# A change to a kernel

A Trainium2 kernel in raw Bass. Each change is traced through the code before it is run; then its result is given, and at the end why.

## The inputs

The reference program's inputs, by name, type and shape:

~~~text
L0_attn_x: float32 [16, 512, 256]
L0_attn_Wqkv: float32 [256, 768]
L0_attn_Wout: float32 [256, 256]
L0_ffn_Wr: float32 [8, 256]
L0_ffn_br: float32 [8]
L0_ffn_Wl1: float32 [8, 256, 1024]
L0_ffn_bl1: float32 [8, 1024]
L0_ffn_Wl2: float32 [8, 512, 256]
L0_ffn_bl2: float32 [8, 256]
L0_ffn_biases_N: float32 [8]
L1_attn_Wq: float32 [256, 256]
L1_attn_bq: float32 [256]
L1_attn_Wk: float32 [256, 256]
L1_attn_bk: float32 [256]
L1_attn_Wv: float32 [256, 256]
L1_attn_bv: float32 [256]
L1_attn_Wo: float32 [256, 256]
L1_attn_bo: float32 [256]
L1_ffn_weight: float32 [256, 256]
~~~

## The kernel

This version passes the check below. Parts that the changes do not touch are left out, as marked.

~~~python
import numpy as np
import concourse.bass as bass
from concourse import mybir
from contextlib import ExitStack
F32 = mybir.dt.float32
F32R = mybir.dt.float32r
BF16 = mybir.dt.bfloat16
I32 = mybir.dt.int32
ALU = mybir.AluOpType
ACT = mybir.ActivationFunctionType
AX = mybir.AxisListType
B, T, D = 16, 512, 256
P = 128
NT = T // P
KC = D // P
H, DH = 16, 16
HG = 4
NG = H // HG
NE, FF = 8, 512
EPS = 1e-5
WINDOW = 128
MASKED = -1e30
STORED = (((0, 3), (0, 2), (0, 1)), ((0, 1), (0, 1), (0, 1), (1, 1), (1, 1), (2, 1)))
STORED_AT = ((0, 3, 5), (0, 1, 2, 3, 4, 5))
NR = 6
VW = DH + 1
RING = 4
ROWS = NR * DH
AUG = ROWS + 2
class Seq:
    def __init__(self, pair, c):
        self.pair, self.c = pair, c
    def __add__(self, n):
        return Seq(self.pair, self.c + n)
    @property
    def slot(self):
        return self.c % 2
    def index(self):
        return self.c if self.pair is None else self.pair * 2 + self.c
    def count(self, per_seq, n=0):
        rest = self.c * per_seq + n
        return max(rest, 0) if self.pair is None else self.pair * (2 * per_seq) + rest
    def slot_count(self, per_use):
        rest = (self.c // 2 + 1) * per_use
        return max(rest, 0) if self.pair is None else self.pair * per_use + rest
def fresh(engine):
    engine.get_value_cache().nocache = True
def bank_steps(first, width):
    out = []
    for b in range(NT):
        w = width(b)
        per = 512 // w
        out += [(b, h, per, first(b), w) for h in range(0, HG, per)]
    return out
def merged(lists):
    out = []
    for items in lists:
        out += items
    return [step for _, _, step in sorted((pos, n, step) for n, (pos, step) in enumerate(out))]
def counted(order, kinds):
    return {st: n for n, st in enumerate(st for st in order if st[0] in kinds)}
held = {}
def attention(nc, name, *args):
    held["attention"] = (name,) + args
def pipeline(nc, name, x_in, x_out, w_all, w_out, tables, biases, window, scale, consts, routed, mixed, ternary_w):
    ident_d, identb_d, masks_d = consts
    if window:
        s_steps = bank_steps(lambda b: max(0, b - 1) * P, lambda b: min(2, b + 1) * P)
        t_steps = bank_steps(lambda b: b * P, lambda b: min(2, NT - b) * P)
    else:
        s_steps = bank_steps(lambda b: 0, lambda b: (b + 1) * P)
        t_steps = bank_steps(lambda b: b * P, lambda b: (NT - b) * P)
    NSG = len(s_steps)
    NS = NSG * NG
    p_width = [w for b, h, per, q0, w in t_steps if h == 0]
    NTAB = tables.shape[0]
    parts_d = nc.dram_tensor(f"{name}_parts_dram", [2, 2, NR, 2, P, T], BF16, kind="Internal").ap()
    def main_steps(i):
        units = [(g, b) for g in range(NG) for b in range(NT)]
        t_of = {b: [k for k, st in enumerate(t_steps) if st[0] == b] for b in range(NT)}
        def scores(u):
            return [(t_steps[k][2] * t_steps[k][4] + 256, ("T", i, u[0], k)) for k in t_of[u[1]]]
        timed = scores(units[0])
        for n, u in enumerate(units):
            nxt = scores(units[n + 1]) if n + 1 < len(units) else []
            timed += nxt[:1] + [(4 * p_width[u[1]], ("PV", i) + u)] + nxt[1:]
        total, at, out = sum(c for c, _ in timed), 0, []
        for c, st in timed:
            out.append(((at + c / 2) / total, st))
            at += c
        return out
    def turn(i):
        s, m, o = i + 1, i + 2, i - 1
        out = []
        if 0 <= i < B:
            out += [(0.05, ("minus", i, 1, 0)), (0.205, ("minus", i, 1, 1))]
            main = main_steps(i)
            out += main
            done = {st[2]: pos for pos, st in main if st[0] == "PV" and st[3] == NT - 1}
            for g in range(NG):
                out.append((done[g] + 0.001, ("sums", i, g)))
                if g < NG - 1:
                    out += [(done[g] + 0.035, ("flip", i, g)), (done[g] + 0.055, ("scale", i, g))]
        if 0 <= o < B:
            out += [(0.02, ("flip", o, NG - 1)), (0.04, ("scale", o, NG - 1)), (0.065, ("back", o, 0)),
                    (0.08, ("back", o, 1)), (0.10, ("out", o, 0)), (0.12, ("out", o, 1)), (0.13, ("add", o, 0)),
                    (0.145, ("add", o, 1))]
            if routed:
                out += [(0.16 + 0.02 * t, ("stats2", o, t)) for t in range(NT)] + [(0.235, ("aggr2", o))]
            else:
                out += [(0.155 + 0.015 * t, ("stats2", o, t)) for t in range(NT)] + [(0.21, ("aggr2", o))]
            if routed:
                out += [(0.28 + 0.02 * t, ("norm2", o, t)) for t in range(NT)]
                out += [(0.15, ("y", o)), (0.50, ("turn2", o, 0)), (0.52, ("turn2", o, 1)), (0.58, ("score", o)),
                        (0.66, ("exp2", o)), (0.79, ("place", o))]
                out += [(0.615 + 0.0175 * k, ("gates", o, k)) for k in range(20)]
            else:
                out += [(0.235 + 0.015 * t, ("norm2", o, t)) for t in range(NT)]
                out += [(0.31, ("turn2", o, 0)), (0.325, ("turn2", o, 1)), (0.37, ("last", o, 0)), (0.385, ("last", o, 1)),
                        (0.40, ("final", o, 0)), (0.415, ("final", o, 1)), (0.42, ("y", o))]
        if routed and 0 <= i - 2 < B:
            out += [(0.115 + 0.014 * k, ("scatter", i - 2, k)) for k in range(2 * NT)]
        if 0 <= s < B:
            lo, hi = 0.03, 0.97
            out += [(lo + (hi - lo) * (k + 0.5) / NS, ("S", s, k // NSG, k % NSG)) for k in range(NS)]
            out += [(0.01, ("v", s)), (0.035, ("vcopy", s, 0)), (0.055, ("vcopy", s, 1)), (0.54, ("minus", s, 0, 0)), (0.68, ("minus", s, 0, 1))]
        for n, at in ((m, -0.5),) * (m == 0) + ((m + 1, 0.55 if routed else 0.435),) * (0 <= m + 1 < B):
            out.append((at, ("load", n)))
            if mixed:
                for t in range(NT):
                    out += [(at - 0.165 + 0.025 * t, ("gather", n, 0, t)), (at + 0.125 + 0.02 * t, ("mix", n, 0, t)),
                            (at + 0.135 + 0.025 * t, ("gather", n, 1, t)), (at + 0.285 + 0.02 * t, ("mix", n, 1, t)),
                            (at + 0.365 + 0.02 * t, ("stats", n, t))]
                out.append((at + 0.465, ("aggr", n)))
            else:
                out += [(at + 0.25 + 0.02 * t, ("stats", n, t)) for t in range(NT)] + [(at + 0.33, ("aggr", n))]
        if biases and 0 <= m < B:
            out.append((0.50, ("shift", m)))
        if 0 <= m < B:
            out += [(0.03 + 0.02 * t, ("norm", m, t)) for t in range(NT)]
            out += [(0.18 if mixed else 0.20, ("turn", m, 0)), (0.195 if mixed else 0.215, ("turn", m, 1))]
            for a in range(2):
                p = 0.24 + 0.19 * a if mixed else 0.27 + 0.13 * a
                out += [(p, ("project", m, a)), (p + 0.04, ("rope", m, a, 0)), (p + 0.065, ("rope", m, a, 1)),
                        (p + 0.15, ("part", m, a, 0)), (p + 0.21, ("part", m, a, 1)), (p + 0.27, ("store", m, a))]
            out += [(0.70 + 0.04 * g, ("stack", m, g)) for g in range(NG - 1)] + [(1.0, ("stack", m, NG - 1))]
        return out
    order = []
    for i in range(-2, B + 2):
        order += merged([turn(i)])
    bank_use = counted([st for st in order if not (st[0] in ("turn", "out", "turn2", "last") and st[2])],
                       ("v", "turn", "project", "out", "turn2", "score", "last"))
    flip_use = counted([st for st in order if st[0] != "minus" or st[3]], ("flip", "back", "minus"))
    ctx = ExitStack()
    with ctx:
        def sb(n, shape, dt=F32):
            return ctx.enter_context(nc.sbuf_tensor(f"{name}_{n}", shape, dt))
        semaphores = []
        def give_back():
            nc.clear_and_free_semaphores(semaphores)
            nc.all_engine_barrier()
        ctx.callback(give_back)
        def sem(n):
            semaphores.append(nc.alloc_semaphore(name=f"{name}_{n}"))
            return semaphores[-1]
        bank = [ctx.enter_context(nc.psum_tensor(f"{name}_bank{i}", [P, 512], F32)) for i in range(8)]
        WB, SB_, TB_, PVB, TRB = bank[0:2], bank[2:4], bank[4:6], bank[6], bank[7]
# ... lines 168 to 194 left out
        qk = sb("qk", [P, 2, 2, T])
        parts = sb("parts", [P, 2, 3, 2, T], BF16)
        qst = [sb(f"qst{i}", [AUG, H, T], BF16) for i in range(2)]
        kst = [sb(f"kst{i}", [AUG, H, T], BF16) for i in range(2)]
        va = [sb(f"va{i}", [P, NT, H * VW + 32 - VW]) for i in range(2)]
        nmax = sb("nmax", [P, NT, H])
        nparts = [sb(f"nparts{i}", [P, NT, 2, H // 2], BF16) for i in range(2)]
        nmt = [sb(f"nmt{i}", [H, T], BF16) for i in range(2)]
        pr = [sb(f"pr{b}", [P, HG, p_width[b]]) for b in range(NT)]
        ou = sb("ou", [P, T])
        rec = [sb(f"rec{i}", [P, NT, HG]) for i in range(2)]
        on = sb("on", [P, NT, D])
        ot = sb("ot", [P, KC, T])
# ... lines 208 to 211 left out
            before = sb("before", [P, P], BF16)
# ... lines 213 to 246 left out
        for h in range(H):
            loads.append((wo[(h % 8) * DH:(h % 8 + 1) * DH, h // 8, :],
                          w_out[(h % HG) * 32:(h % HG) * 32 + DH, h // HG, :]))
        if routed:
            loads += [(below[:, :, :], below_d.partition_broadcast(P)), (before[:, :], before_d),
# ... lines 252 to 263 left out
        with nc.Block() as block:
            @block.sync
            def _(sp):
                sp.dma_start(w_raw, w_all).then_inc(w_loaded, 16)
                for dst, src in loads:
                    sp.dma_start(dst, src).then_inc(const_loaded, 16)
                sp.wait_ge(const_loaded, 16 * len(loads))
            @block.gpsimd
            def _(pool):
                nc.gpsimd.memset(power[:, :], -0.5)
                if not window:
                    nc.gpsimd.memset(smask[:, 0:T - P], 0.0)
                for i in range(2):
                    nc.gpsimd.memset(va[i][:, :, :], 0.0).then_inc(fills, 1)
                pool.wait_ge(fills, 2)
                for i in range(2):
                    nc.gpsimd.memset(va[i][:, :, 0:H * VW].rearrange("p t (h d) -> p t h d", h=H)[:, :, :, DH:DH + 1],
                                     1.0).then_inc(fills, 1)
                pool.wait_ge(fills, 4)
            @block.scalar
            def _(act):
                act.wait_ge(w_loaded, 16)
                nc.scalar.copy(wh[:, :, :], w_raw).then_inc(wh_done, 1)
            @block.vector
            def _(dve):
                for i in range(2):
                    nc.vector.memset(kst[i][ROWS:AUG, :, :], 1.0)
                if routed:
                    nc.vector.memset(ones[:, :], 1.0)
# ... lines 293 to 299 left out
                if biases:
                    dve.wait_ge(const_loaded, 16 * len(loads))
                    for c in range(KC):
                        last = nc.vector.tensor_copy(bvc[:, c, 1:P], bvc[:, c, 0:1].broadcast_to([P, P - 1]))
# ... lines 304 to 307 left out
                if mixed:
                    nc.vector.memset(all_ones, 1.0)
                    nc.vector.tensor_reduce(rowsum, tw, AX.XY, ALU.add, apply_absolute_value=True).then_inc(tern_step, 1)
                    dve.wait_ge(tern_step, 2)
                    nc.vector.tensor_scalar(factor[:, :], WB[1][:, 0:1], 1.0 / (D * D), EPS, ALU.mult, ALU.max)\
                        .then_inc(tern_step, 1)
                    dve.wait_ge(tern_step, 3)
                    nc.vector.reciprocal(inverse, factor[:, :]).then_inc(tern_step, 1)
                    dve.wait_ge(tern_step, 4)
                    nc.vector.tensor_scalar(tq, tw, inverse, None, ALU.mult).then_inc(tern_step, 1)
                    dve.wait_ge(tern_step, 5)
                    magic = 1.5 * 2.0 ** 23
                    nc.vector.tensor_scalar(tw, tq, magic, None, ALU.add).then_inc(tern_step, 1)
                    dve.wait_ge(tern_step, 6)
                    nc.vector.tensor_scalar(tq, tw, magic, -1.0, ALU.subtract, ALU.max).then_inc(tern_step, 1)
                    dve.wait_ge(tern_step, 7)
                    nc.vector.tensor_scalar(tern[:, :, :], tq, 1.0, None, ALU.min).then_inc(tern_step, 1)
                    dve.wait_ge(tern_step, 8)
            if biases:
                @block.tensor
                def _(pe):
                    pe.wait_ge(bias_step, 1)
                    for c in range(KC):
                        last = nc.tensor.matmul(WB[0][:, 0:D], bvc[:, c, :], wo[:, c, :], start=(c == 0),
                                                stop=(c == KC - 1))
                    last.then_inc(bias_step, 1)
                    pe.wait_ge(tern_step, 1)
                    nc.tensor.matmul(WB[1][:, 0:1], all_ones, rowsum, start=True, stop=True).then_inc(tern_step, 1)
        x_loaded = [sem(f"x_loaded{i}") for i in range(RING)]
        parts_stored = [sem(f"parts_stored{i}") for i in range(2)]
        stack_loaded = [[sem(f"stack_loaded{i}{g}") for g in range(NG)] for i in range(2)]
        nmax_loaded = [[sem(f"nmax_loaded{i}{half}") for half in range(2)] for i in range(2)]
        y_stored = [sem(f"y_stored{i}") for i in range(RING)]
        stats_done, stats2_done = sem("stats_done"), sem("stats2_done")
        var_done, var2_done = sem("var_done"), sem("var2_done")
        ve_done, ve2_done = sem("ve_done"), sem("ve2_done")
        rstd_done, rstd2_done = sem("rstd_done"), sem("rstd2_done")
        shift_done, shift2_done = sem("shift_done"), sem("shift2_done")
        xn_done, xn2_done = sem("xn_done"), sem("xn2_done")
        shifted = sem("shifted")
        exped = sem("exped")
        chosen_done = sem("chosen_done")
        gates_step = sem("gates_step")
        rows_done = sem("rows_done")
        scattered = [sem(f"scattered{i}") for i in range(2)]
        gathered = [sem(f"gathered{t}") for t in range(NT)]
        mixed_in = sem("mixed_in")
        bank_full = [sem(f"bank_full{n}") for n in range(2)]
        bank_free = [sem(f"bank_free{n}") for n in range(2)]
        xh_done = sem("xh_done")
        xl_done = sem("xl_done")
        qk_rotated = sem("qk_rotated")
# ... lines 360 to 365 left out
        nhigh_done = sem("nhigh_done")
        nparts_done = sem("nparts_done")
        t_done = sem("t_done")
        exp_done = sem("exp_done")
        pv_done = sem("pv_done")
        pv_copied = sem("pv_copied")
        flip_full = sem("flip_full")
        flip_free = sem("flip_free")
        rec_done = sem("rec_done")
        res_done = sem("res_done")
        block = ctx.enter_context(nc.Block())
        @block.sync
        def _(sp):
            for st in order:
                if st[0] == "load":
                    m = st[1]
                    if m >= RING:
                        sp.wait_ge(y_stored[m % RING], 16 * (m // RING))
                        sp.wait_ge(xn2_done, NT * (m - RING + 1))
                    sp.dma_start(xt[m % RING][:, :, :], x_in[m].rearrange("(t p) d -> p t d", p=P))\
                        .then_inc(x_loaded[m % RING], 16)
                elif st[0] == "store":
                    m, a = st[1:]
                    sp.wait_ge(part2_done, 2 * m + a + 1)
                    for r, (p0, np_) in enumerate(STORED[a]):
                        src = parts[:, a, p0:p0 + np_]
                        dst = parts_d[m % 2, a, STORED_AT[a][r]:STORED_AT[a][r] + np_]
                        sp.dma_start(dst.rearrange("r b p n -> p (r b) n"), src.rearrange("p r b n -> p (r b) n"))\
                            .then_inc(parts_stored[a], 16)
                elif st[0] == "stack":
                    m, g = st[1:]
                    if g == 0:
                        for a in range(2):
                            sp.wait_ge(parts_stored[a], 16 * len(STORED[a]) * (m + 1))
                    sp.wait_ge(t_done, max(0, (m - 2) * NS + (g + 1) * NSG))
                    for a, dst in enumerate((qst, kst)):
                        rows = parts_d[m % 2, a].rearrange("r b p n -> (r b p) n").rearrange("(d h) n -> d h n", h=H)
                        sp.dma_start(dst[m % 2][0:ROWS, g * HG:(g + 1) * HG, :], rows[:, g * HG:(g + 1) * HG, :])\
                            .then_inc(stack_loaded[m % 2][g], 16)
                elif st[0] == "minus" and st[3] == 1:
                    s, half = st[1:3]
                    sp.wait_ge(flip_free, flip_use[st] + 1)
                    sp.dma_start(qst[s % 2][ROWS:AUG, half * H // 2:(half + 1) * H // 2, :], nmt[half][:, :])\
                        .then_inc(nmax_loaded[s % 2][half], 16)
                elif st[0] == "y":
                    o = st[1]
                    for n in range(2):
                        sp.wait_ge(bank_free[n], bank_use["out" if routed else "last", o, 0] + 1)
                    sp.dma_start(x_out[o].rearrange("(t p) d -> p t d", p=P), xt[o % RING][:, :, :])\
                        .then_inc(y_stored[o % RING], 16)
            for i in range(RING):
                sp.wait_ge(y_stored[i], 16 * (B // RING))
        @block.gpsimd
        def _(pool):
            for st in order:
                if st[0] == "aggr":
                    m = st[1]
                    pool.wait_ge(var_done, m + 1)
                    pool.wait_ge(xn_done, NT * m)
                    nc.gpsimd.tensor_scalar_mul(lean[:, :], mv[:, :, 0], -1.0)
# ... lines 426 to 441 left out
                elif st[0] == "scatter":
                    r, k, t = st[1], st[2] // NT, st[2] % NT
                    pool.wait_ge(rows_done, r + 1)
                    pool.indirect_dma_start(
                        xs, bass.IndirectOffsetOnAxis(ap=row[r % 2][:, k, t:t + 1], axis=0),
                        rn[r % 2][:, t, :], None).then_inc(scattered[r % 2], 16)
                elif st[0] == "gather":
                    m, k, t = st[1:]
                    pool.wait_ge(mixed_in, max(0, NT * (2 * m + k - 1) + t + 1))
                    pool.indirect_dma_start(
                        yg[:, t, :], None, ys,
                        bass.IndirectOffsetOnAxis(ap=yrow[:, k, m * NT + t:m * NT + t + 1], axis=0))\
                        .then_inc(gathered[t], 16)
                elif st[0] == "rope" and st[3] == 1:
                    m, a = st[1:3]
                    at = 2 * m + a
                    pool.wait_ge(bank_free[1], bank_use["project", m, a] + 1)
                    pool.wait_ge(part2_done, max(0, at - 1))
                    nc.gpsimd.tensor_tensor(qk[:, a, 0, :], rt[:, 0, :], rt[:, 1, :], ALU.subtract)
                    nc.gpsimd.tensor_tensor(qk[:, a, 1, :], rt[:, 2, :], rt[:, 3, :], ALU.add).then_inc(qk_rotated, 1)
                elif st[0] == "part":
                    m, a, p = st[1:]
                    at = 2 * m + a
                    if p == 0:
                        pool.wait_ge(part0_done, at + 1)
                        nc.gpsimd.tensor_tensor(qk[:, a], qk[:, a], parts[:, a, 0], ALU.subtract)\
                            .then_inc(rest1_done, 1)
                    else:
                        pool.wait_ge(part1_done, at + 1)
                        nc.gpsimd.tensor_tensor(parts[:, a, 2], qk[:, a], parts[:, a, 1], ALU.subtract)\
                            .then_inc(part2_done, 1)
                elif st[0] == "shift":
# ... lines 474 to 482 left out
        def _(act):
            for st in order:
# ... lines 485 to 494 left out
                elif st[0] == "norm2":
                    o, t = st[1:]
                    if t == 0:
# ... lines 498 to 502 left out
                        else:
                            act.wait_ge(bank_full[1], bank_use["turn", min(o + 3, B - 1), 0] + 1)
                    dst = rn[o % 2] if routed else xn
                    nc.scalar.activation(dst[:, t, :], xt[o % RING][:, t, :], ACT.Identity,
                                         bias=shift2[:, t:t + 1], scale=rstd2[:, t:t + 1]).then_inc(xn2_done, 1)
                elif st[0] == "turn2":
                    o, c = st[1:]
                    act.wait_ge(bank_full[c], bank_use["turn2", o, 0] + 1)
                    act.wait_ge(bank_full[1], bank_use["out", o, 0] + 1)
                    nc.scalar.copy(ot[:, c, :], WB[c][:, :]).then_inc(bank_free[c], 1)
                elif st[0] == "exp2":
                    r = st[1]
                    act.wait_ge(shifted, r + 1)
                    nc.scalar.activation(ex[:, :, :], sc[:, :, :], ACT.Exp).then_inc(exped, 1)
                elif st[0] == "turn":
                    m, c = st[1:]
                    act.wait_ge(bank_full[c], bank_use["turn", m, 0] + 1)
                    if m:
                        act.wait_ge(bank_full[1], bank_use["v", m - 1] + 1)
                    nc.scalar.copy(xh[:, c, :], WB[c][:, :]).then_inc(xh_done, 1)
                elif st[0] == "part":
                    m, a, p = st[1:]
                    at = 2 * m + a
                    if p == 0:
                        act.wait_ge(qk_rotated, at + 1)
                        act.wait_ge(parts_stored[a], 16 * len(STORED[a]) * m)
                        nc.scalar.copy(parts[:, a, 0], qk[:, a]).then_inc(part0_done, 1)
                    else:
                        act.wait_ge(rest1_done, at + 1)
                        nc.scalar.copy(parts[:, a, 1], qk[:, a]).then_inc(part1_done, 1)
                elif st[0] == "vcopy":
                    s, n = st[1:]
                    if n == 0:
                        act.wait_ge(pv_done, max(0, s - 1) * NG * NT)
                    act.wait_ge(bank_full[n], bank_use["v", s] + 1)
                    nc.scalar.copy(va[s % 2][:, 2 * n:2 * n + 2, 0:H * VW]
                                   .rearrange("p t (h d) -> p t h d", h=H)[:, :, :, 0:DH],
                                   WB[n][:, :].rearrange("p (t h d) -> p t h d", t=2, h=H)).then_inc(bank_free[n], 1)
                elif st[0] == "minus" and st[3] == 1:
                    s, half = st[1:3]
                    act.wait_ge(flip_full, flip_use[st] + 1)
                    if s:
                        act.wait_ge(nmax_loaded[(s - 1) % 2][half], 16 * ((s - 1) // 2 + 1))
                    nc.scalar.copy(nmt[half][:, :], TRB[0:H, 0:T // 2].bitcast(BF16)).then_inc(flip_free, 1)
                elif st[0] == "T":
                    i, g, k = st[1:]
                    b, h, per, q0, w = t_steps[k]
                    at = i * NS + g * NSG + k
                    act.wait_ge(t_done, at + 1)
                    if h == 0:
                        act.wait_ge(pv_done, max(0, i * NG * NT + (g - 1) * NT + b + 1))
                    nc.scalar.activation(pr[b][:, h:h + per, :],
                                         TB_[at % 2][:, 0:per * w].rearrange("p (h w) -> p h w", h=per),
                                         ACT.Exp, scale=scale).then_inc(exp_done, 1)
                elif st[0] == "sums":
                    i, g = st[1:]
                    at = i * NG + g
                    act.wait_ge(pv_done, i * NG * NT + (g + 1) * NT)
                    if at >= 1:
                        act.wait_ge(flip_full, flip_use["flip", (at - 1) // NG, (at - 1) % NG] + 1)
                    nc.scalar.copy(ou[:, :], PVB[:, :]).then_inc(pv_copied, 1)
                elif st[0] == "back":
# ... lines 565 to 571 left out
        def _(dve):
            GATES = 18
            def by_token(v):
                return v.unsqueeze(2).broadcast_to([P, NT, NE])
            def over(v, axis):
                return v.unsqueeze(axis).broadcast_to([P, NT, NE, NE])
            def choices(v):
                return v.unsqueeze(1).broadcast_to([P, 2, NT, NE])
            for st in order:
# ... lines 581 to 624 left out
                elif st[0] == "gates":
# ... lines 626 to 631 left out
                    elif k == 1:
                        dve.wait_ge(bank_free[0], bank_use["score", r] + 1)
                        nc.vector.tensor_tensor(bs[:, :, :], sc[:, :, :],
                                                bnb[:, :].unsqueeze(1).broadcast_to([P, NT, NE]), ALU.add)
                        nc.vector.tensor_reduce(red[:, 0, :], sc[:, :, :], AX.X, ALU.max).then_inc(gates_step, 1)
                    elif k == 2:
                        dve.wait_ge(gates_step, GATES * r + 1)
# ... lines 639 to 649 left out
                    elif k == 5:
                        dve.wait_ge(gates_step, GATES * r + 3)
                        nc.vector.tensor_tensor(gt[:, :, :, :], ge[:, :, :, :], gt[:, :, :, :], ALU.max)\
                            .then_inc(gates_step, 1)
                    elif k == 6:
# ... lines 655 to 742 left out
                elif st[0] == "S":
                    s, g, n = st[1:]
                    qb, h, per, _, w = s_steps[n]
                    at = s * NS + g * NSG + n
                    dve.wait_ge(s_done, at + 1)
                    if g in (0, 2) and n == 0:
                        dve.wait_ge(nparts_done, max(0, 2 * s + g // 2 - 1))
                    for j in range(per):
                        hh = g * HG + h + j
                        last = nc.vector.tensor_tensor_reduce(
                            junk[:, at % 2, j * w:(j + 1) * w], SB_[at % 2][:, j * w:(j + 1) * w], smask[:, T - w:T], scale=-1.0, scalar=3e38,
                            op0=ALU.add, op1=ALU.min, accum_out=nmax[:, qb, hh:hh + 1])
                    last.then_inc(max_done, 1)
                elif st[0] == "minus" and st[3] == 0:
                    s, half = st[1:3]
                    dve.wait_ge(max_done, s * NS + (half + 1) * (NS // 2))
                    if s:
                        dve.wait_ge(flip_full, flip_use["minus", s - 1, half, 1] + 1)
                    heads = nmax[:, :, half * H // 2:(half + 1) * H // 2]
                    nc.vector.tensor_copy(nparts[half][:, :, 0, :], heads).then_inc(nhigh_done, 1)
# ... lines 763 to 765 left out
                elif st[0] == "scale":
                    i, g = st[1:]
                    at = i * NG + g
                    by_head = TRB[:, :].rearrange("p (t j r) -> p t j r", t=NT, j=HG)
                    dve.wait_ge(flip_full, flip_use["flip", i, g] + 1)
                    nc.vector.reciprocal(rec[g % 2][:, :, :], by_head[:, :, :, DH]).then_inc(rec_done, 1)
                    dve.wait_ge(rec_done, at + 1)
                    if g == 0 and i:
                        dve.wait_ge(flip_full, flip_use["back", i - 1, 1] + 1)
                    nc.vector.tensor_tensor(
                        on[:, :, g * HG * DH:(g + 1) * HG * DH].rearrange("p t (j d) -> p t j d", d=DH),
                        by_head[:, :, :, 0:DH], rec[g % 2][:, :, :].unsqueeze(3).broadcast_to([P, NT, HG, DH]),
                        ALU.mult).then_inc(flip_free, 1)
                elif st[0] == "add":
# ... lines 780 to 790 left out
        def _(pe):
            def product(out, lhs, rhs, n):
                k = 0
                for c in range(KC):
                    for l, r in ((0, 0), (1, 0), (0, 1)):
                        last = nc.tensor.matmul(out, lhs[l](c), rhs[r](c), start=(k == 0), stop=(k == 3 * KC - 1))
                        k += 1
                return last
            def mask_it(out, rhs):
                return nc.tensor.matmul(out, identb[:, :], rhs, start=False, stop=True, skip_group_check=True)
            for st in order:
# ... lines 802 to 809 left out
                elif st[0] == "turn2":
                    o, c = st[1:]
                    pe.wait_ge(xn2_done, NT * (o + 1))
                    pe.wait_ge(bank_free[c], bank_use["turn2", o, 0])
                    src = rn[o % 2] if routed else xn
                    for t in range(NT):
                        last = nc.tensor.transpose(WB[c][:, t * P:(t + 1) * P], src[:, t, c * P:(c + 1) * P],
                                                   ident[:, :])
                    last.then_inc(bank_full[c], 1)
# ... lines 819 to 848 left out
                    m, a = st[1:]
                    for n in range(2):
                        col = (2 * a + n) * P
                        pe.wait_ge(bank_free[n], bank_use[st])
                        if a == 0:
                            pe.wait_ge(bank_free[1], bank_use[st])
                        product(WB[n][:, :], [lambda c: wh[:, c, col:col + P], lambda c: wl[:, c, col:col + P]],
                                [lambda c: xh[:, c, :], lambda c: xl[:, c, :]], T).then_inc(bank_full[n], 1)
                elif st[0] == "v":
                    s = st[1]
                    for n in range(2):
                        pe.wait_ge(bank_free[n], bank_use[st])
                        for t in range(2 * n, 2 * n + 2):
                            last = product(WB[n][:, (t % 2) * D:(t % 2 + 1) * D],
                                           [lambda c: xh[:, c, t * P:(t + 1) * P], lambda c: xl[:, c, t * P:(t + 1) * P]],
                                           [lambda c: wh[:, c, 2 * D:], lambda c: wl[:, c, 2 * D:]], D)
                        last.then_inc(bank_full[n], 1)
                elif st[0] == "S":
                    s, g, n = st[1:]
                    qb, h, per, k0, w = s_steps[n]
                    at = s * NS + g * NSG + n
                    if n == 0:
                        pe.wait_ge(stack_loaded[s % 2][g], 32 * (s // 2 + 1))
                    pe.wait_ge(max_done, max(0, at - 1))
                    out = SB_[at % 2]
                    q, k = qst[s % 2], kst[s % 2]
                    for j in range(per):
                        hh = g * HG + h + j
                        last = nc.tensor.matmul(out[:, j * w:(j + 1) * w], q[0:ROWS, hh, qb * P:(qb + 1) * P],
                                                k[0:ROWS, hh, k0:k0 + w], start=True, stop=True)
                    last.then_inc(s_done, 1)
                elif st[0] == "minus" and st[3] == 1:
                    s, half = st[1:3]
                    pe.wait_ge(nparts_done, 2 * s + half + 1)
                    pe.wait_ge(flip_free, flip_use[st])
                    for t in range(NT):
                        last = nc.tensor.transpose(TRB[0:H, t * P // 2:(t + 1) * P // 2].bitcast(BF16),
                                                   nparts[half][:, t].rearrange("p r h -> p (r h)"), identb[:, :])
                    last.then_inc(flip_full, 1)
                elif st[0] == "T":
                    i, g, n = st[1:]
                    b, h, per, q0, w = t_steps[n]
                    at = i * NS + g * NSG + n
                    if n == 0 and g in (0, 2):
                        pe.wait_ge(nmax_loaded[i % 2][g // 2], 16 * (i // 2 + 1))
                    pe.wait_ge(exp_done, max(0, at - 1))
                    q, k = qst[i % 2], kst[i % 2]
                    out = TB_[at % 2]
                    for j in range(per):
                        hh = g * HG + h + j
                        nc.tensor.matmul(out[:, j * w:(j + 1) * w], k[0:AUG, hh, b * P:(b + 1) * P],
                                         q[0:AUG, hh, q0:q0 + w], start=(j == 0), stop=False, skip_group_check=True)
                    if window:
                        mask_it(out[:, 0:per * w], mask[:, 0 if w > P else 1, :]).then_inc(t_done, 1)
                    else:
                        mask_it(out[:, 0:per * w].rearrange("p (h w) -> p h w", h=per)[:, :, 0:P],
                                mask[:, 1, 0:per * P].rearrange("p (h w) -> p h w", h=per)).then_inc(t_done, 1)
                elif st[0] == "PV":
                    i, g, b = st[1:]
                    if b == 0:
                        pe.wait_ge(pv_copied, i * NG + g)
                    if (g, b) == (0, 0):
                        for n in range(2):
                            pe.wait_ge(bank_free[n], bank_use["v", i] + 1)
                    n = max(k for k, step in enumerate(t_steps) if step[0] == b)
                    _, _, _, q0, w = t_steps[n]
                    pe.wait_ge(exp_done, i * NS + g * NSG + n + 1)
                    for j in range(HG):
                        last = nc.tensor.matmul(PVB[32 * j:32 * (j + 1), q0:q0 + w], va[i % 2][:, b, (g * HG + j) * VW:(g * HG + j) * VW + 32],
                                                pr[b][:, j, :], start=(b == 0), stop=(b == NT - 1), skip_group_check=True)
                    last.then_inc(pv_done, 1)
                elif st[0] == "flip":
                    i, g = st[1:]
                    pe.wait_ge(pv_copied, i * NG + g + 1)
                    pe.wait_ge(flip_free, flip_use[st])
                    for t in range(NT):
# ... lines 925 to 942 left out
TILE = T
REGION = B * T + TILE
TILES = ((2 * B * T + NE * (TILE - 1)) // TILE + 1) // 2 * 2
FC = FF // P
def turns_of_two(fori, step, count):
    step(None, Seq(None, 0))
    step(Seq(None, 0), Seq(None, 1))
    step(Seq(None, 1), Seq(None, 2))
    with fori(1, count // 2 - 1) as pair:
        for c in range(2):
            step(Seq(pair, c), Seq(pair, c + 1))
    step(Seq(None, count - 2), Seq(None, count - 1))
    step(Seq(None, count - 1), None)
def route(nc, x_in, xs, wr_d, br_d, bn_d, below_d, before_d, ident_d, choice):
    pipeline(nc, *held["attention"], (xs, wr_d, br_d, bn_d, below_d, before_d, choice), None, None)
def experts(nc, xs, ys, w1_d, b1_d, w2_d, b2_d, starts_d, ident_d, choice, yrow):
    gate, place, expert, taken = choice
    gate_d = nc.dram_tensor("gate_dram", [P, 2, B * NT], F32, kind="Internal").ap()
    yrow_d = nc.dram_tensor("yrow_dram", [P, 2, B * NT], I32, kind="Internal").ap()
    held["choice"] = (gate_d, yrow_d)
    ctx = ExitStack()
    with ctx:
        def sb(n, shape, dt=F32):
            return ctx.enter_context(nc.sbuf_tensor(f"e_{n}", shape, dt))
        def sem(n):
            return ctx.enter_context(nc.semaphore(f"e_{n}"))
        bank = [ctx.enter_context(nc.psum_tensor(f"e_bank{i}", [P, 512], F32)) for i in range(8)]
        AB, BB, YB, TB = bank[0:2], bank[2:4], bank[4:6], bank[6:8]
        NW = KC * 2 * FF + FC * D
        ident = sb("ident", [P, P])
        zeros = sb("zeros", [P, NT, D])
        tab = sb("tab", [1, 2, TILES], I32)
        rows = sb("rows", [1, NE], I32)
        w_raw = [sb(f"w_raw{i}", [P, NW]) for i in range(2)]
        wh = [sb(f"wh{i}", [P, NW], F32R) for i in range(2)]
# ... lines 978 to 988 left out
        def first(w):
            return w[:, 0:KC * 2 * FF].rearrange("p (c n) -> p c n", c=KC)
        def second(w):
            return w[:, KC * 2 * FF:].rearrange("p (c n) -> p c n", c=FC)
# ... lines 993 to 1010 left out
        with ExitStack() as inner:
            def tmp(n, shape, dt=F32):
                return inner.enter_context(nc.sbuf_tensor(f"e_{n}", shape, dt))
            NJ, PLAN = B * T // TILE, 23
# ... lines 1015 to 1033 left out
            with nc.Block() as block:
                @block.sync
                def _(sp):
                    sp.dma_start(ident[:, :], ident_d).then_inc(const_loaded, 16)
                    sp.dma_start(starts[:, :], starts_d.partition_broadcast(P)).then_inc(const_loaded, 16)
                    sp.wait_ge(plan_done, 1)
                    for e in range(NE):
                        n = sp.value_load(rows[0:1, e:e + 1], min_val=0, max_val=B * T)
                        sp.dma_start(xs[bass.ds(n + e * REGION, TILE), :].rearrange("(t p) d -> p t d", p=P),
                                     zeros[:, :, :]).then_inc(padded, 16)
                    sp.dma_start(gate_d, gate[:, :, :]).then_inc(padded, 16)
                    sp.wait_ge(plan_step, PLAN)
                    sp.dma_start(yrow_d, yrow[:, :, :]).then_inc(padded, 16)
                    sp.wait_ge(padded, 16 * (NE + 2))
                @block.vector
                def _(dve):
                    done = [0]
                    def then(instruction):
                        done[0] += 1
                        instruction.then_inc(plan_step, 1)
                        dve.wait_ge(plan_step, done[0])
                    def by_expert(v, n):
                        return v.unsqueeze(2).broadcast_to([P, n, NE])
                    def experts_of(v, n):
                        return v.unsqueeze(1).broadcast_to([P, n, NE])
# ... lines 1059 to 1079 left out
                    nc.vector.tensor_copy(tab[:, 1, :], at[0:1, :])
                    nc.vector.tensor_copy(rows[:, :], taken[0:1, :]).then_inc(plan_done, 1)
                    for k in range(2):
                        then(nc.vector.tensor_tensor(same[:, k], experts_of(numbers, B * NT),
# ... lines 1084 to 1091 left out
        with nc.Block() as block:
# ... lines 1093 to 1114 left out
            def _(pool):
                def store(s):
                    pool.wait_ge(y_done, s.count(2, 2))
                    pool.sem_inc(carrier, 1)
                    pool.dma_start(ys[bass.ds(s.index() * TILE, TILE), :].rearrange("(t p) d -> p t d", p=P),
                                   yt[:, :, :]).then_inc(y_stored, 16)
                def step(s, m):
                    fresh(pool)
                    if m:
                        for n, part in enumerate((first, second)):
                            pool.wait_ge(wh_done, m.count(2, n + 1))
                            nc.gpsimd.tensor_tensor(part(wl[m.slot]), part(w_raw[m.slot]),
                                                    part(wh[m.slot]).bitcast(F32), ALU.subtract).then_inc(wl_done, 1)
                    if s and not (isinstance(s.index(), int) and s.index() == 0):
                        store(s + -1)
                    if s and not m:
                        store(s)
# ... lines 1132 to 1134 left out
            def _(act):
                def step(s, m):
                    fresh(act)
                    for f in range(FC):
# ... lines 1139 to 1151 left out
                        if m and f in (0, 2):
# ... lines 1153 to 1156 left out
                            else:
                                act.wait_ge(y_projected, (m + -1).count(2))
                            nc.scalar.copy(part(wh[m.slot]), part(w_raw[m.slot])).then_inc(wh_done, 1)
                turns_of_two(act.Fori, step, TILES)
            @block.vector
            def _(dve):
                def outputs(s):
                    dve.wait_ge(y_stored, s.count(16))
                    for n in range(2):
                        dve.wait_ge(y_projected, s.count(2, n + 1))
                        nc.vector.tensor_tensor(yt[:, 2 * n:2 * n + 2, :],
                                                YB[n][:, :].rearrange("p (t d) -> p t d", t=2),
                                                b2[s.slot][:, :].unsqueeze(1).broadcast_to([P, 2, D]), ALU.add)\
                            .then_inc(y_done, 1)
# ... lines 1171 to 1192 left out
            def _(pe):
                def hidden(s, f):
                    pe.wait_ge(silu_done, s.count(FC, max(0, f - 1)))
                    pe.wait_ge(gf_done, s.count(FC, max(0, f - 1)))
                    for out, col in ((AB[f % 2], f * P), (BB[f % 2], FF + f * P)):
                        p = 0
                        for kc in range(KC):
                            for w, x in ((wh, xh), (wl, xh), (wh, xl)):
                                last = nc.tensor.matmul(out[:, :], first(w[s.slot])[:, kc, col:col + P],
                                                        x[s.slot][:, kc, :], start=(p == 0), stop=(p == 3 * KC - 1))
                                p += 1
                    last.then_inc(ab_done, 1)
# ... lines 1205 to 1240 left out
def combine(nc, x_in, x_out, ys, gate, yrow):
    held["mixed"] = (x_in, ys)
def ternary(nc, x_in, x_out, w_d, ident_d):
    name, _, _, w_all, w_out, tables, biases, window, scale, consts = held["attention"]
    x1, ys = held["mixed"]
    pipeline(nc, name, x1, x_out, w_all, w_out, tables, biases, window, scale, consts, None,
             (ys,) + held["choice"], w_d)
def rotary_tables():
    theta = (1.0 / 10000.0 ** (np.arange(DH // 2, dtype=np.float32) / np.float32(DH // 2))).astype(np.float32)
    f = np.arange(T, dtype=np.float32)[:, None] * theta[None, :]
    return np.stack([np.repeat(g(f).T, H, axis=0) for g in (np.cos, np.sin)]).astype(np.float32)
# ... lines 1252 to 1265 left out
def masks():
    r, c = np.arange(P)[:, None], np.arange(P)[None, :]
    lower = np.where(c <= r, 0.0, MASKED)
    before = np.where(c > r, 0.0, MASKED)
    return np.stack([np.tile(m, (1, 512 // m.shape[1])) for m in (
        np.concatenate([before, lower], 1), lower,
        np.concatenate([lower.T, before.T], 1), lower.T)], 1).astype(mybir.dt.np(BF16))
def chunked(w):
    return np.ascontiguousarray(w.reshape(KC, P, -1).transpose(1, 0, 2))
def kernel(**inputs):
# ... lines 1276 to 1281 left out
    def padded_out(w):
        out = np.zeros((NG, HG, 32, D), np.float32)
        out[:, :, :DH] = w.reshape(NG, HG, DH, D)
        return np.ascontiguousarray(out.reshape(NG, P, D).transpose(1, 0, 2))
# ... lines 1286 to 1309 left out
    d = {k: nc.dram_tensor(f"in_{k}", v.shape, mybir.dt.from_np(v.dtype), kind="ExternalInput").ap()
         for k, v in arrays.items()}
    out = nc.dram_tensor("out", [B, T, D], F32, kind="ExternalOutput").ap()
    x1, x2, x3 = (nc.dram_tensor(n, [B, T, D], F32, kind="Internal").ap() for n in ("x1", "x2", "x3"))
    consts = (d["ident"], d["identb"], d["masks"])
    attention(nc, "a0", d["x"], x1, d["w0"], d["wo0"], d["tab0"], None, True, DH ** -0.5, consts)
    xs = nc.dram_tensor("xs", [NE * REGION, D], F32, kind="Internal").ap()
    ys = nc.dram_tensor("ys", [TILES * TILE, D], F32, kind="Internal").ap()
    with ExitStack() as ctx:
        gate, place, expert = (ctx.enter_context(nc.sbuf_tensor(n, [P, 2, B * NT], F32))
                               for n in ("gate", "place", "expert"))
        taken = ctx.enter_context(nc.sbuf_tensor("taken", [P, NE], F32))
        yrow = ctx.enter_context(nc.sbuf_tensor("yrow", [P, 2, B * NT], I32))
# ... lines 1323 to 1332 left out
~~~

## The check

Each version is built for the chip and then run in the instruction-level simulator with its race detector on. The run must end, and the outputs must be finite and agree with the reference within bounds. A version can fail by a data race, a semaphore race, a deadlock, NaN or inf, wrong values, a read of memory that it has not written, or a refusal by the build. The simulator fills memory that was never written with NaN and refuses most reads of bytes that still belong to an earlier tile.

## Change 1, to the kernel above

~~~diff
--- before.py
+++ after.py
@@ -74,7 +74,6 @@
     NS = NSG * NG
     p_width = [w for b, h, per, q0, w in t_steps if h == 0]
     NTAB = tables.shape[0]
-    parts_d = nc.dram_tensor(f"{name}_parts_dram", [2, 2, NR, 2, P, T], BF16, kind="Internal").ap()
     def main_steps(i):
         units = [(g, b) for g in range(NG) for b in range(NT)]
         t_of = {b: [k for k, st in enumerate(t_steps) if st[0] == b] for b in range(NT)}
@@ -121,7 +120,7 @@
         if routed and 0 <= i - 2 < B:
             out += [(0.115 + 0.014 * k, ("scatter", i - 2, k)) for k in range(2 * NT)]
         if 0 <= s < B:
-            lo, hi = 0.03, 0.97
+            lo, hi = 0.20, 0.98
             out += [(lo + (hi - lo) * (k + 0.5) / NS, ("S", s, k // NSG, k % NSG)) for k in range(NS)]
             out += [(0.01, ("v", s)), (0.035, ("vcopy", s, 0)), (0.055, ("vcopy", s, 1)), (0.54, ("minus", s, 0, 0)), (0.68, ("minus", s, 0, 1))]
         for n, at in ((m, -0.5),) * (m == 0) + ((m + 1, 0.55 if routed else 0.435),) * (0 <= m + 1 < B):
@@ -142,8 +141,7 @@
             for a in range(2):
                 p = 0.24 + 0.19 * a if mixed else 0.27 + 0.13 * a
                 out += [(p, ("project", m, a)), (p + 0.04, ("rope", m, a, 0)), (p + 0.065, ("rope", m, a, 1)),
-                        (p + 0.15, ("part", m, a, 0)), (p + 0.21, ("part", m, a, 1)), (p + 0.27, ("store", m, a))]
-            out += [(0.70 + 0.04 * g, ("stack", m, g)) for g in range(NG - 1)] + [(1.0, ("stack", m, NG - 1))]
+                        (p + 0.15, ("part", m, a, 0)), (p + 0.21, ("part", m, a, 1)), (0.995 + 0.001 * a, ("stack", m, a))]
         return out
     order = []
     for i in range(-2, B + 2):
@@ -334,8 +332,7 @@
                     pe.wait_ge(tern_step, 1)
                     nc.tensor.matmul(WB[1][:, 0:1], all_ones, rowsum, start=True, stop=True).then_inc(tern_step, 1)
         x_loaded = [sem(f"x_loaded{i}") for i in range(RING)]
-        parts_stored = [sem(f"parts_stored{i}") for i in range(2)]
-        stack_loaded = [[sem(f"stack_loaded{i}{g}") for g in range(NG)] for i in range(2)]
+        stack_loaded = [sem(f"stack_loaded{i}") for i in range(2)]
         nmax_loaded = [[sem(f"nmax_loaded{i}{half}") for half in range(2)] for i in range(2)]
         y_stored = [sem(f"y_stored{i}") for i in range(RING)]
         stats_done, stats2_done = sem("stats_done"), sem("stats2_done")
@@ -384,24 +381,17 @@
                         sp.wait_ge(xn2_done, NT * (m - RING + 1))
                     sp.dma_start(xt[m % RING][:, :, :], x_in[m].rearrange("(t p) d -> p t d", p=P))\
                         .then_inc(x_loaded[m % RING], 16)
-                elif st[0] == "store":
+                elif st[0] == "stack":
                     m, a = st[1:]
                     sp.wait_ge(part2_done, 2 * m + a + 1)
+                    sp.wait_ge(t_done, max(0, (m - 1) * NS))
+                    dst = (qst, kst)[a][m % 2]
                     for r, (p0, np_) in enumerate(STORED[a]):
-                        src = parts[:, a, p0:p0 + np_]
-                        dst = parts_d[m % 2, a, STORED_AT[a][r]:STORED_AT[a][r] + np_]
-                        sp.dma_start(dst.rearrange("r b p n -> p (r b) n"), src.rearrange("p r b n -> p (r b) n"))\
-                            .then_inc(parts_stored[a], 16)
-                elif st[0] == "stack":
-                    m, g = st[1:]
-                    if g == 0:
-                        for a in range(2):
-                            sp.wait_ge(parts_stored[a], 16 * len(STORED[a]) * (m + 1))
-                    sp.wait_ge(t_done, max(0, (m - 2) * NS + (g + 1) * NSG))
-                    for a, dst in enumerate((qst, kst)):
-                        rows = parts_d[m % 2, a].rearrange("r b p n -> (r b p) n").rearrange("(d h) n -> d h n", h=H)
-                        sp.dma_start(dst[m % 2][0:ROWS, g * HG:(g + 1) * HG, :], rows[:, g * HG:(g + 1) * HG, :])\
-                            .then_inc(stack_loaded[m % 2][g], 16)
+                        for p in range(np_):
+                            for b in range(2):
+                                at = ((STORED_AT[a][r] + p) * 2 + b) * (DH // 2)
+                                sp.dma_start(dst[at:at + DH // 2, :, :], parts[:, a, p0 + p, b, :])\
+                                    .then_inc(stack_loaded[m % 2], 16)
                 elif st[0] == "minus" and st[3] == 1:
                     s, half = st[1:3]
                     sp.wait_ge(flip_free, flip_use[st] + 1)
@@ -525,7 +515,8 @@
                     at = 2 * m + a
                     if p == 0:
                         act.wait_ge(qk_rotated, at + 1)
-                        act.wait_ge(parts_stored[a], 16 * len(STORED[a]) * m)
+                        if m:
+                            act.wait_ge(stack_loaded[(m - 1) % 2], 16 * 4 * NR * ((m - 1) // 2 + 1))
                         nc.scalar.copy(parts[:, a, 0], qk[:, a]).then_inc(part0_done, 1)
                     else:
                         act.wait_ge(rest1_done, at + 1)
@@ -867,8 +858,8 @@
                     s, g, n = st[1:]
                     qb, h, per, k0, w = s_steps[n]
                     at = s * NS + g * NSG + n
-                    if n == 0:
-                        pe.wait_ge(stack_loaded[s % 2][g], 32 * (s // 2 + 1))
+                    if (g, n) == (0, 0):
+                        pe.wait_ge(stack_loaded[s % 2], 16 * 4 * NR * (s // 2 + 1))
                     pe.wait_ge(max_done, max(0, at - 1))
                     out = SB_[at % 2]
                     q, k = qst[s % 2], kst[s % 2]
~~~

### Trace

1. Hunks in order.
- `parts_d`, the DRAM bounce buffer, is deleted.
- The S placement changes from `lo, hi = 0.03, 0.97` to `0.20, 0.98`. This moves every ("S", s, g, n) in the shared `order` list, which PE and DVE walk.
- The "store" and four per-group "stack" entries become one ("stack", m, a) at 0.995 + 0.001·a.
- `parts_stored` goes, and `stack_loaded` becomes one semaphore per slot.
- The SP branches become direct SBUF-to-SBUF DMAs from `parts` to `qst`/`kst`.
- The ACT "part" wait moves from `parts_stored` to `stack_loaded`.
- The PE "S" wait becomes one wait at (g, n) == (0, 0).

2. DRAM bounce removal: do the rows still land in the same place? The old path flattened [r, b, p] and split it as (d h) with h = 16, so element (r, b, p) went to row d = (2r+b)·8 + p//16, head p%16. The new code has `at = ((STORED_AT[a][r] + p) * 2 + b) * (DH // 2)` with DH//2 = 8, and writes `dst[at:at + DH // 2, :, :]`, which is [8, 16, 512], from [128, 512]. Walking partitions in order puts p at row at + p//16, head p%16. The two agree. The last block has row 5, b = 1: at = 88, ending at 96 = ROWS, so rows 96 and 97 (the maximum and ones rows) are not touched.

3. Are the two sides legal? The destination steps partitions only in dim 0, and the later dims stay inside the partition row (16·512 elements), which is what the Trainium skill's SBUF page requires. The source steps partitions in dim 0 too. Unequal shapes with equal counts (65,536 elements each) also occur in the retained `minus` DMA, [2, 8, T] from [16, T]. Both sides are BF16, so there is no cast on the SP queue.

4. Counts. For a = 0, STORED gives 3+2+1 = 6 rows; for a = 1 it gives six entries of 1. Times two values of b that is 12 DMAs per a and 24 per sequence, 16·24 = 384 = 16·4·NR. PE waits 384·(s//2+1) and ACT waits 384·((m-1)//2+1). For s = 0 that is 384, for s = 3 it is 768. Both waits are for the full total on a slot's semaphore. Could increments of the next use of the slot mix in? Stack m+2 is held by `sp.wait_ge(t_done, max(0, (m - 1) * NS))`, that is, after all T of m, which follow S of m and its wait on 384. That closes the mixing.

5. Overwrite of `qst`/`kst`. Stack m writes slot m%2, last read by T of m-2. The wait (m-1)·NS counts all T steps through m-2. The S reads of m-2 are earlier: T's `nmax_loaded` wait for group 2 needs half 1, which needs max_done at (m-2)·NS + NS. So both readers are finished.

6. Overwrite of `parts`. ACT's part 0 of m waits for the whole of stack m-1. Parts 1 and 2 follow through `rest1_done` and `part1_done`. The reader is therefore finished before each write. SP's read waits `part2_done` 2m+a+1, which is after the part 0 and part 1 writes by its own chain.

7. SP order. Stack m sits at 0.995 of turn m-2 and waits for all T of that turn's sequence. T of group 2 needs the half-1 "minus" DMA at 0.205 of the same turn, which is ahead on SP. The stack does not block that DMA.

8. Now the S positions. S step k sits at 0.20 + 0.78·(k+0.5)/NS. The attention arguments are `tables, None, True`, so window is True. s_steps: b = 0 has w = 128 and per = 4, one step; b = 1, 2, 3 have w = 256 and per = 2, two steps each. NSG = 7, NS = 28. The unchanged entry is `("minus", s, 0, 0)` at 0.54, and `merged` sorts by position.

9. Question: does DVE reach that minus before it has produced the S results it waits for? DVE executes
`dve.wait_ge(max_done, s * NS + (half + 1) * (NS // 2))`
so half 0 of s = 0 needs max_done ≥ 14. `max_done` is raised once per S step by DVE itself: `last.then_inc(max_done, 1)`. By position:
- k = 11: 0.20 + 0.78·11.5/28 = 0.5204, before 0.54.
- k = 12: 0.20 + 0.78·12.5/28 = 0.5482, after 0.54.
- k = 13: 0.5761, after 0.54.

Only k = 0..11 precede it, so max_done is 12 when DVE stops at a wait for 14. The increments 13 and 14 come from DVE instructions further down the same stream, behind that wait. Under the old values k = 13 sat at 0.03 + 0.94·13.5/28 = 0.4832, ahead of 0.54, so the wait was satisfiable.

10. Could anyone else raise `max_done`? The printed increment is only in DVE's S branch. `counted` does not reorder `order`, and the engines are handed `order` in list order. PE's S step 14 waits `max_done` ≥ 13 and stops too; the ("minus", 0, 0, 1) transpose at 0.68 waits for `nparts_done`, which follows the stalled DVE step. The stall occurs in turn i = -1, for s = 0, with no dependence on timing. For a middle sequence s = 5 the same arithmetic gives 5·28 + 12 = 152 against 154.

11. Half 1 for completeness: ("minus", i, 1, 0) at 0.05 of the next turn follows all 28 S steps (the last is at 0.966), so that one would be satisfiable.

12. Does anything fail sooner? Before the stall, the new accesses are stack 0 and possibly stack 1, into separate slots, with the waits of steps 4 to 6. The opening `memset(kst[i][ROWS:AUG...])` is on disjoint rows. S of s = 0 reads rows 0:96 after 384. No race or unwritten read turns up among the printed lines. Some branches of DVE and ACT are left out, and they cannot place an instruction of DVE's S branch ahead of the minus entry.

13. Weighing. The direct copy, its counts and its overwrite guards hold. The moved S window does not fit the unmoved 0.54 entry: DVE waits for 14 of its own increments after issuing 12. That is certain on every schedule and is met in the first pipeline's second turn. The forecast is a deadlock.

Verdict before the run: it deadlocks (chance of passing: 3 in 100).

### Result

The version deadlocked.

~~~text
DeadlockException: Deadlock detected!
simulate(): machine quiescent with 32 timeline(s) still parked — deadlock:
  core 0 I-160: parked on SemWait { wait: SyncWait { sync_type: semaphore, id: 165, ant_name: Some("a0_flip_free"), wait_mode: sem_ge_imm, wait_value: Some(1), wait_reg: None }, receive_overhead_ns: 0 }
  core 0 I-1807: parked on SemWait { wait: SyncWait { sync_type: semaphore, id: 164, ant_name: Some("a0_flip_full"), wait_mode: sem_ge_imm, wait_value: Some(1), wait_reg: None }, receive_overhead_ns: 8 }
  core 0 I-4061: parked on SemWait { wait: SyncWait { sync_type: semaphore, id: 157, ant_name: Some("a0_max_done"), wait_mode: sem_ge_imm, wait_value: Some(14), wait_reg: None }, receive_overhead_ns: 7 }
[cut]
~~~

## Trying a fix

Step 9 found this fault: the wait on `a0_max_done` for 14 in I-4061 is DVE's half-0 "minus", placed at 0.54 ahead of S steps 12 and 13. That entry must follow k = 13 at 0.5761; moving it keeps the later S window.

~~~diff
--- before.py
+++ after.py
@@ -123,5 +123,5 @@
             lo, hi = 0.20, 0.98
             out += [(lo + (hi - lo) * (k + 0.5) / NS, ("S", s, k // NSG, k % NSG)) for k in range(NS)]
-            out += [(0.01, ("v", s)), (0.035, ("vcopy", s, 0)), (0.055, ("vcopy", s, 1)), (0.54, ("minus", s, 0, 0)), (0.68, ("minus", s, 0, 1))]
+            out += [(0.01, ("v", s)), (0.035, ("vcopy", s, 0)), (0.055, ("vcopy", s, 1)), (0.60, ("minus", s, 0, 0)), (0.68, ("minus", s, 0, 1))]
         for n, at in ((m, -0.5),) * (m == 0) + ((m + 1, 0.55 if routed else 0.435),) * (0 <= m + 1 < B):
             out.append((at, ("load", n)))
~~~

At 0.60 the entry follows k = 13, so all 14 increments precede DVE's wait. With `window` false, NS is 44 and k = 21 sits at 0.5811, also ahead. The transpose at 0.68 still follows, and `flip_use` does not count the moved entry. The risk is a fault in the direct copy that later sequences would first show; its counts and guards look closed, so a pass is likely. Chance of passing: 87 in 100.

The patched version passed the check.

The run confirms that the stall is gone with the direct copy and the `0.20, 0.98` window both kept; the patched version was not run on a chip. The patch cures the fault and adds no wait: S steps 0 to 13 now precede the half-0 "minus". It gives up part of the gap between that entry and the transpose at 0.68. No run tested the hunks singly, so none of them is proven alone.

## Why change 1 failed

The code decides this: DVE issues `order` in sequence, so a wait for a count that only later steps of the same stream raise can never be met. Nothing but list position protected the half-0 "minus" before the change: no wait and no other engine stands in for the missing increments. The old window put the S steps that it counts ahead of it, and the change moved those steps without it.

A chip would hang as well (not run): the Trainium skill's TensorE page gives VectorE a strict FIFO queue.

The trace in hindsight. The cause was reached, decided by step 9, and the passing run bears it out. The positions 0.5204, 0.5482, 0.5761 and 0.4832, NSG = 7, NS = 28, and 152 against 154 recount correctly.

Step 12 is false in "stack 0 and possibly stack 1". Stack 1 stands at 0.995 of turn -1, behind SP's ("minus", 0, 0, 1) at 0.68, which waits `flip_free` for 1. The message shows that wait parked, so only stack 0 is issued.

The patched version keeps the direct DMAs, and its run found no fault in their layout, counts and guards (steps 2 to 7). Step 3 cites the wrong page: the SBUF page states its dim-0 rule for compute-engine operands, and for DMA queues it refers to the Trainium skill's page "DMA: Bandwidth & Descriptors". Step 12 also leaned on left-out DVE and ACT branches, which the result does not contradict.

To carry over. When a change moves steps in a position-sorted schedule that each engine executes in order, recount, for every step, moved or not, that waits on a semaphore its own engine raises, how many of those increments now come before it. Where another engine raises the semaphore, check that no increment the wait needs depends on a step behind that wait.
